# A change to a kernel

A Trainium2 kernel in raw Bass. Each change is traced through the code before it is run; then its result is given, and at the end why.

## The inputs

The reference program's inputs, by name, type and shape:

~~~text
x: float32 [3327, 128]
adj: float32 [3327, 3327]
L0_gnn_W: float32 [128, 128]
L0_gnn_b: float32 [128]
L1_gnn_cmt_weight: float32 [4096, 1]
L1_gnn_W: float32 [128, 128]
L1_gnn_a1: float32 [128, 1]
L1_gnn_a2: float32 [128, 1]
L2_gnn_node_weight: float32 [256, 128]
L2_gnn_node_bias: float32 [128]
L2_gnn_edge_weight: float32 [128, 128]
L2_gnn_edge_bias: float32 [128]
L3_gnn_gat_W: float32 [3, 128, 128]
L3_gnn_gat_a: float32 [3, 256, 1]
L3_gnn_edge_Wih: float32 [384, 128]
L3_gnn_edge_Whh: float32 [384, 128]
L3_gnn_edge_bih: float32 [384]
L3_gnn_edge_bhh: float32 [384]
L3_gnn_node_Wih: float32 [384, 128]
L3_gnn_node_Whh: float32 [384, 128]
L3_gnn_node_bih: float32 [384]
L3_gnn_node_bhh: float32 [384]
~~~

## The kernel

This version passes the check below. Parts that the changes do not touch are left out, as marked.

~~~python
from contextlib import ExitStack
import concourse.bass as bass
from concourse import mybir
from concourse.alu_op_type import AluOpType as ALU
ACT = mybir.ActivationFunctionType
AX = mybir.AxisListType
F32, BF16, F16, F8, I8, I32 = (mybir.dt.float32, mybir.dt.bfloat16, mybir.dt.float16, mybir.dt.float8e4,
                               mybir.dt.int8, mybir.dt.int32)
N, F = 3327, 128
P = 128
TILES = -(-N // P)
NP = TILES * P
GROUPS = TILES // 2
# ... lines 14 to 19 stand in the diff
FAR = -1e30
MAX_WIDTH = 512
# ... lines 22 to 27 stand in the diff
WINDOWS = 14
HW_ = HEADS * WINDOWS
ROUND64 = 1.5 * 2.0 ** 23
SPAN = 40.0
def program(nc, d, out):
    ctx = ExitStack()
    with ctx:
        def sb(name, shape, dt=F32):
            return ctx.enter_context(nc.sbuf_tensor(name, shape, dt))
        def sem(name):
            return ctx.enter_context(nc.semaphore(name))
        x = sb("x", [P, TILES, F])
        y = sb("y", [P, TILES, F])
        xT = sb("xT", [P, NP])
# ... lines 42 to 46 left out
        arena = sb("arena", [P, TILES * NP // 4])
        def piece(space, at, width):
            return space[:, at:at + width]
        pos8 = arena[:].bitcast(F8).rearrange("p (t n) -> p t n", t=TILES)
        E = [piece(arena, k * NP, NP) for k in range(3)]
# ... lines 52 to 55 left out
        UT = shared
        nat = [shared[:], es_flat, xT[:], y[:].rearrange("p t f -> p (t f)")]
        EL = [piece(ring_flat, 0, NP), piece(ring_flat, NP, NP), es_flat, shared[:]]
        rp = xT
        turned_tile = EL[0:2]
        mbc_general = [piece(arena, k * NP, NP) for k in (3, 4)]
        turned_general = piece(arena, 5 * NP, NP)
        x16 = shared[:].bitcast(F16).rearrange("p (t k f) -> p t k f", t=TILES, k=2)
        V = shared[:]
        wh = piece(shared, 0, TILES * P // 2).bitcast(BF16).rearrange("p (t c) -> p t c", t=TILES)
        WH_END = TILES * P // 2
        oh = piece(shared, WH_END, TILES * HW_ // 2).bitcast(BF16).rearrange("p (q c) -> p q c", c=WINDOWS)
        WS = WH_END + TILES * HW_ // 2
        T3, tw, dl, a0 = (piece(shared, WS + k * BT * HW_, BT * HW_) for k in range(4))
        ub = sb("ub", [P, 2, MAX_WIDTH])
        upb = piece(es_flat, 0, 2 * MAX_WIDTH).rearrange("p (a n) -> p a n", a=2)
        unb = piece(es_flat, 16 * F, 2 * MAX_WIDTH).rearrange("p (a n) -> p a n", a=2)
        binned = unb
        bench = sb("bench", [P, 4 * GW])
        stage = piece(bench, 2 * GW, 2 * GW).rearrange("p (a n) -> p a n", a=2)
        w2_diag = piece(bench, 2 * GW, P)
        scaled = piece(bench, 0, 4 * P).rearrange("p (a n) -> p a n", a=4)
        hb4 = piece(bench, 0, BT * F).rearrange("p (a f) -> p a f", a=BT)
        nm16 = piece(bench, 2 * GW, 2 * GW).bitcast(F16).rearrange("p (a n) -> p a n", a=2)[:, :, 0:MAX_WIDTH]
        Q78 = TILES * HEADS
        raw, e_, dd, idx, ctr, tt_, r1, r2, v_ = (piece(bench, k * Q78, Q78) for k in range(9))
        gscr, g6 = (piece(bench, k * 6 * TILES, 6 * TILES).rearrange("p (t r) -> p t r", r=6) for k in range(2))
        hb = sb("hb", [P, 2, F])
        ident = sb("ident", [P, P])
        nid = sb("nid", [P, P])
# ... lines 86 to 91 left out
        W0 = sb("W0", [P, F])
        W1 = sb("W1", [P, F])
        ub_flat = ub[:].rearrange("p a n -> p (a n)")
        W1T = piece(ub_flat, 0, F)
        gWT = piece(ub_flat, F, HEADS * F).rearrange("p (k f) -> p k f", k=HEADS)
        a1 = piece(ub_flat, 4 * F, 2)
# ... lines 98 to 109 left out
        gru = sb("gru", [P, 4, G3])
        gb = sb("gb", [P, 2, 4, F])
        gs = sb("gs", [P, TILES, VR // 2 + 32], BF16)
        b0 = sb("b0", [P, F])
# ... lines 114 to 116 left out
        rs, sd, D, dg, mn, fin, less_gap, rz = (cols[:, k, :] for k in range(8))
# ... lines 118 to 125 left out
        row = sb("row", [1, 4])
        flag = sb("flag", [1, 4], I32)
# ... lines 128 to 141 left out
        ps = ctx.enter_context(nc.psum_tensor("ps", [P, 8, MAX_WIDTH], F32))
# ... lines 143 to 147 left out
        def Z0(par):
            return ps[:, (7, 0)[par], 0:GW].rearrange("p (a f) -> p a f", a=2)
        def GT(par):
            return ps[:, 4 + 2 * par:6 + 2 * par, :]
        V_kept = nc.dram_tensor("V_kept", [P, NP], F32, kind="Internal").ap()
        points_kept = nc.dram_tensor("points_kept", [HEADS, NP], BF16, kind="Internal").ap()
        weights_in = sem("weights_in")
        x_in = sem("x_in")
# ... lines 156 to 162 left out
        wprod = sem("wprod")
        late_prod = sem("late_prod")
        nat_in = [sem(f"nat_in{k}") for k in range(4)]
        nat_used = sem("nat_used")
# ... lines 167 to 172 stand in the diff
        diag_done = sem("diag_done")
        small = sem("small")
        flag_row = sem("flag_row")
        flag_ready = sem("flag_ready")
# ... lines 177 to 179 left out
        sd_done = sem("sd_done")
        D_done = sem("D_done")
        xs_done = sem("xs_done")
        u_done = sem("u_done")
        u_out = sem("u_out")
        z_done = sem("z_done")
        z_out = sem("z_out")
        y_done = sem("y_done")
# ... lines 188 to 297 left out
        late_spaces = [one_space, LateCell(shared[:, NP // 2:NP // 2 + 8 * F], one_space),
                       LateCell(es_flat[:, 16 * F:24 * F], one_space)]
        LATE_AT = [3, 9, 15]
        three_spaces = [Cells(ring_flat[:, 16 * F * n:16 * F * (n + 1)]) for n in range(3)]
        state_weights = gb[:, 1].rearrange("p a f -> p (a f)")
        WEIGHTS_A_TILE, WEIGHTS_PE, WEIGHTS_VE = 4, 8, 9
# ... lines 304 to 309 stand in the diff
        RP_ACT, FIRST = 5, 4
        PARTS = [(0, FIRST * MAX_WIDTH), (FIRST * MAX_WIDTH, NP)]
        MIN_TILES = [t for t in range(TILES) if t not in RELU_TILES]
        PART1, PART2 = 12, 24
# ... lines 314 to 321 left out
        WRITE_AT, ROWS_AT, SPREAD_AT = 6, 8, 18
        POINTS_AT = {6: 1, 10: 2}
        LAST_BANKS = (7, 0, 1, 2, 3, 4, 7)
        def NG(par):
# ... lines 326 to 338 stand in the diff
            eng.wait_ge(flag_ready, which + 1)
            usual = eng.value_load(flag[0:1, which:which + 1], min_val=0, max_val=1)
            with eng.If(usual):
                section(False)
            with eng.Else():
                section(True)
        GL = 18
        def passed(eng, s):
            eng.sem_inc(s, 1)
        def ge(eng, s, value):
            if not isinstance(value, int) or value > 0:
                eng.wait_ge(s, value)
        def tiles_of(b):
            return range(b * BT, min((b + 1) * BT, TILES))
        def by_tile(bank, rows):
            by = ps[:, bank, :].rearrange("p (s q r) -> p q s r", s=BT, q=4)
# ... lines 355 to 361 left out
        def chunks():
            for b, (o_, w) in enumerate(BLOCKS):
                for t in range(TILES):
                    yield b * TILES + t, b, t, o_, w
        @block.sync
        def _(sp):
            early = [(dst, d[name]) for dst, name in ((W0[:], "W0"), (W1[:], "W1"), (W1T, "W1T"), (a1, "a12"))]
            early += [(b0[:], d["b0"].to_broadcast([P, F]))]
            late = [(dst, d[name]) for dst, name in ((W2[:], "W2"), (gW[:], "gW"), (gWT, "gWT"), (ga, "ga"), (gru[:], "gru"))]
            late += [(b2_two[:, 0], d["b2"][0:1].to_broadcast([P, F])), (b2_two[:, 1], d["b2"][1:2].to_broadcast([P, F]))]
            for e in range(2):
                late += [(gb[:, e, 1:4].rearrange("p a f -> p (a f)"), d["gbi"][e:e + 1].to_broadcast([P, G3])),
# ... lines 374 to 396 stand in the diff
            def layer2(general):
                if general:
                    for t in range(TILES):
                        sp.wait_ge(gl_ve, GL * t)
# ... lines 401 to 404 left out
                        sp.dma_start(EL[0], d["adj"][t // 2, :, t % 2]).then_inc(gl_in, 16)
# ... lines 406 to 414 left out
            def kept(negative):
# ... lines 416 to 421 left out
            def spread_points(k):
                sp.dma_start(tops[k], points_kept[k:k + 1].to_broadcast([P, NP])).then_inc(points_in[k], 16)
            for n, b, t, o_, w in chunks():
# ... lines 425 to 429 left out
                if b == SUMS + 2 and t == ROWS_AT:
                    sp.wait_ge(sw_done, NB)
                    sp.dma_start(rows[0], d["adjR"][0]).then_inc(row_in[0], 16)
                    sp.dma_start(row_at(1), d["adjR"][1]).then_inc(row_in[1], 16)
# ... lines 434 to 437 left out
            def heads(general):
# ... lines 439 to 452 left out
                for n in range(2, HEADS * TILES):
                    ge(sp, q_ready, n - 2)
                    sp.dma_start(rows[n % 3], d["adjR"][n % TILES]).then_inc(row_in[n % 3], 16)
# ... lines 456 to 459 left out
            full = N // P
            def write(first, last):
                sp.dma_start(out[first * P:last * P].rearrange("(t p) f -> p t f", p=P), x[:, first:last]).then_inc(out_done, 16)
# ... lines 463 to 473 left out
        def _(pool):
# ... lines 475 to 477 left out
            g_.affine_select(out=ident[:], in_=ones[:], compare_op=ALU.is_equal, fill=0.0, base=0,
                             pattern=[[-1, P]], channel_multiplier=1).then_inc(consts, 1)
# ... lines 480 to 482 left out
            g_.affine_select(out=lone[:], in_=ones[:, 0:1], compare_op=ALU.is_ge, fill=0.0, base=1 - P,
                             pattern=[[0, 1]], channel_multiplier=1).then_inc(consts, 1)
# ... lines 485 to 488 left out
            g_.affine_select(out=selE4[:], in_=selE4[:], compare_op=ALU.is_ge, fill=0.0, base=2,
                             pattern=[[32, 4], [3, 2 * HEADS]], channel_multiplier=-1)
# ... lines 491 to 497 left out
            def layer2(general):
# ... lines 499 to 507 left out
                for k in range(GROUPS):
                    pool.wait_ge(z_out, 2 + GROUPS + k + 1)
                    g_.tensor_tensor(y[:, 2 * k:2 * k + 2], hb4[:, 2 * (k % 2):2 * (k % 2) + 2], x[:, 2 * k:2 * k + 2],
                                     ALU.add).then_inc(y_done, 1)
            either(pool, layer2, 1)
            for b in range(NB):
                pool.wait_ge(ring_free, CHUNKS + R2 + (b + 1) * TILES)
                for t in tiles_of(b):
                    cut = pos8[:, t, t * P:(t + 1) * P]
                    g_.tensor_tensor(cut, cut, nid[:], ALU.mult, saturate=False).then_inc(cut8, 1)
            def negative_pattern(negative):
                if negative:
                    for n, b, t, o_, w in chunks():
                        if t // BT == b:
                            pool.wait_ge(nblock_in[n % 2], (n // 2 + 1) * 16)
                            cut = unb[:, n % 2, (t % BT) * P:(t % BT + 1) * P]
                            g_.tensor_tensor(cut, cut, nid[:], ALU.mult).then_inc(nblock_cut, 1)
            def ring_cuts(blocks):
                for b in blocks:
                    for t in tiles_of(b):
                        pool.wait_ge(ring_in[t % CHUNKS], ring_count(R3, b, t) * 16)
                        cut = ring[:, t % CHUNKS, (t % BT) * P:(t % BT + 1) * P]
                        g_.tensor_tensor(cut, cut, nid[:], ALU.mult).then_inc(cut_ring, 1)
# ... lines 531 to 533 left out
            def heads(general):
                if general:
                    return
                for n in range(HEADS * TILES):
                    t = n % TILES
                    pool.wait_ge(row_in[n % 3], (n // 3 + 1) * 16)
                    cut = row_at(n)[:, t * P:(t + 1) * P]
                    g_.tensor_tensor(cut, cut, nid[:], ALU.mult).then_inc(row_cut, 1)
# ... lines 542 to 547 left out
        def _(act):
            A_ = nc.scalar.activation
            def copy_u(g):
                act.wait_ge(last_block, g // 2 + 1)
                ge(act, z_done, 2 + g - 1)
                A_(ub[:, g % 2, 0:GW], ps_flat[:, g * GW:(g + 1) * GW], ACT.Copy).then_inc(u_out, 1)
            def dot(g):
                act.wait_ge(yw_done, g + 1)
                for t in (2 * g, 2 * g + 1):
                    op = A_(yw[:, t], yw[:, t], ACT.Copy, accum_out=mn[:, t:t + 1])
                op.then_inc(dot_done, 1)
            def roots(n, lo, hi):
                act.wait_ge(mv_done, n + 1)
                A_(std[:, lo:hi], var[:, lo:hi], ACT.Sqrt, bias=epsc[:], scale=1 / F).then_inc(root, 1)
            def turn_copy(n, b, bank, sums=None):
                o_, w = BLOCKS[b]
                act.wait_ge(turned, n + 1)
                if sums is None:
                    A_(xT[:, o_:o_ + w], ps[:, bank, 0:w], ACT.Copy).then_inc(xT_done, 1)
                    return
                real = min(w, N - o_)
                op = A_(xT[:, o_:o_ + real], ps[:, bank, 0:real], ACT.Copy, accum_out=sums[:, b:b + 1])
# ... lines 570 to 582 stand in the diff
                    dot(g - 3)
            roots(0, 0, TILES)
            for g in range(GROUPS - 3, GROUPS):
                dot(g)
            A_(zf[:, 0:1], ones[:, 0:1], ACT.Exp)
            def row_scores(b):
                o_, w = BLOCKS[b]
                act.wait_ge(f1_done, b + 1)
                A_(rp[:, o_:o_ + w], ps[:, b, 0:w], ACT.Relu, bias=spans[:, 0:1]).then_inc(rp_done, 1)
            for b in range(NB):
                turn_copy(b, b, TURN1[b], xs7)
                if b == 2:
                    act.wait_ge(small, GAP_READY)
# ... lines 596 to 601 left out
            def layer2(general):
                if general:
                    for b, (o_, w) in enumerate(BLOCKS):
                        act.wait_ge(gl_mm, b + 1)
                        A_(shared[:, o_:o_ + w], ps[:, b, 0:w], ACT.Copy).then_inc(gl_bc, 1)
                    for t in range(TILES):
                        act.wait_ge(gl_ve, GL * t + 7)
                        A_(EL[0], EL[0], ACT.Exp, bias=zf[:, 1:2], accum_out=zf[:, 0:1]).then_inc(gl_ac, 1)
                        act.wait_ge(gl_pe, 9 * t + 8)
                        A_(ub[:, 0, 0:P], ps[:, 7, 0:P], ACT.Copy).then_inc(gl_ac, 1)
                    return
                for t in range(TILES):
                    if t in RELU_TILES:
# ... lines 615 to 618 left out
                        A_(EL[t % 4], rp[:], ACT.Relu, scale=-1.0, bias=gap[:, t:t + 1]).then_inc(relu1, 1)
                        act.wait_ge(relu1, RELU_TILES.index(t) + 1)
                        A_(EL[t % 4], EL[t % 4], ACT.Exp, scale=1 - ALPHA, bias=less_gap[:, t:t + 1]).then_inc(exp1, 1)
                    elif t == 0:
                        for n, (lo, hi) in enumerate(PARTS):
                            act.wait_ge(low1_part, n + 1)
                            A_(EL[0][:, lo:hi], EL[0][:, lo:hi], ACT.Exp, scale=ALPHA - 1, bias=faint[:, 0:1]).then_inc(exp1_part, 1)
                    else:
                        act.wait_ge(low1, MIN_TILES.index(t))
                        A_(EL[t % 4], EL[t % 4], ACT.Exp, scale=ALPHA - 1, bias=faint[:, t:t + 1]).then_inc(exp1, 1)
# ... lines 629 to 635 left out
                act.wait_ge(small, XSB_READY)
# ... lines 637 to 652 left out
            for b, (o_, w) in enumerate(BLOCKS):
                par = b % 2
# ... lines 655 to 770 left out
            def node():
                def node_tanh(g):
# ... lines 773 to 775 left out
                    A_(three_spaces[g % 3].pre, NG(g % 2)[:, :, F:G3], ACT.Tanh, scale=0.5).then_inc(th_done, 1)
                def node_cand(g):
                    gru_cand(GROUPS + g, three_spaces[g % 3])
                for g in range(GROUPS):
                    act.wait_ge(u7_done, g + 1)
                    ge(act, g3_done, GROUPS + g - 1)
                    A_(ub[:, g % 2, 0:GW], NU(g % 2), ACT.Copy, scale=1.0 / HEADS).then_inc(u7_out, 1)
# ... lines 783 to 790 left out
                act.wait_ge(small, OUT_READY)
                for t in range(OUT_VE, TILES):
                    A_(x[:, t], y[:, t], ACT.Identity, scale=rstd[:, t:t + 1], bias=diff[:, t:t + 1]).then_inc(x_rest, 1)
# ... lines 794 to 798 left out
        def _(pe):
            mm = nc.tensor.matmul
            pe.sem_inc(z_done, 2)
            pe.wait_ge(consts, CONSTS)
            def weight_products():
                pe.wait_ge(weights_in, W_EARLY)
                mm(ps[:, 7, 0:2], lhsT=W1T, rhs=a1, start=True, stop=True)
                mm(ps[:, 7, P:2 * P], lhsT=lone[:].to_broadcast([P, P]), rhs=W1[:], start=True, stop=True).then_inc(wprod, 1)
            def spread_w2():
                pe.wait_ge(small, DIAG_READY)
                mm(ps[:, 7, 3 * P:4 * P], lhsT=ones[:], rhs=w2_diag, start=True, stop=True).then_inc(w2_spread, 1)
            def product(seq, g, par, w, Z):
                pe.wait_ge(u_out, seq * GROUPS + g + 1)
                pe.wait_ge(z_out, seq * GROUPS + g + (2 if is_(g, 0) else 1))
                for tt in range(2):
                    last = mm(Z(par)[:, tt], lhsT=ub[:, par, tt * P:(tt + 1) * P], rhs=w, start=True, stop=True)
                last.then_inc(z_done, 1)
            def turn(first, before, banks):
                for b, (o_, w) in enumerate(BLOCKS):
                    pe.wait_ge(x_done, first + (o_ + w) // P)
                    if b >= len(banks):
                        pe.wait_ge(xT_done, before + b + 1 - len(banks))
# ... lines 821 to 852 stand in the diff
                mm(ps[:, b, 0:w], lhsT=w12[:, 0:1].to_broadcast([P, P]), rhs=xT[:, o_:o_ + w], start=True, stop=True).then_inc(f1_done, 1)
            for b, (o_, w) in enumerate(BLOCKS):
                pe.wait_ge(x_done, (o_ + w) // P)
                if 3 <= b < NB - 1:
                    pe.wait_ge(xT_done, b - 2)
                for q in range(w // P):
                    last = nc.tensor.transpose(ps[:, TURN1[b], q * P:(q + 1) * P], x[:, o_ // P + q], ident[:])
                last.then_inc(turned, 1)
                if b == 1:
                    pe.wait_ge(small, FM_READY)
                    nc.tensor.transpose(ps[0:2, 7, P:2 * P], fm, ident[:]).then_inc(span_turned, 1)
                if b == 2:
                    pe.wait_ge(small, FR_READY)
                    mm(ps[:, 7, 2 * P:2 * P + 2], lhsT=ones[0:2, :], rhs=fr[:, 2:4], start=True, stop=True).then_inc(span_spread, 1)
# ... lines 867 to 869 left out
            def layer2(general):
                if general:
                    pe.wait_ge(gl_pre, 1)
                    mm(ps[:, 7, 0:P], lhsT=ones[:], rhs=hb[:, 0], start=True, stop=True).then_inc(gl_row, 1)
# ... lines 874 to 880 left out
                    for t in range(TILES):
# ... lines 882 to 894 left out
                        mm(ps[:, 7, P:2 * P], lhsT=ub[:, 0, 0:P], rhs=W1[:], start=True, stop=True).then_inc(gl_pe, 1)
                    pe.wait_ge(gl_ve, GL * TILES)
                    pe.sem_inc(z_done, GROUPS)
# ... lines 898 to 911 left out
                for k in range(GROUPS):
                    last = max(k // 2, k - 1 if k < NB else 0, NB - 1 if k == GROUPS - 1 else 0)
                    pe.wait_ge(ut1, last // 2 + 1)
# ... lines 915 to 928 left out
            def after_layer2(negative):
                def layer3(negative):
                    def product3(b):
# ... lines 932 to 939 left out
                        for tt, t in enumerate(tiles_of(b)):
                            for k, (u, w) in enumerate(parts):
                                last = mm(ps[:, 6 + b % 2, tt * P:(tt + 1) * P], lhsT=u[:, b % 2, tt * P:(tt + 1) * P],
                                          rhs=W2[:, w], start=(k == 0), stop=(k == len(parts) - 1))
                        last.then_inc(z2_done, 1)
                    for n, b, t, o_, w in chunks():
                        par = b % 2
# ... lines 947 to 957 left out
                        first, final = t == 0, t == TILES - 1
# ... lines 959 to 973 left out
                def gate_products(k, u, cut, xcut):
                    ge(pe, g_out, k - 1)
                    par = k % 2
                    for tt in range(2):
# ... lines 978 to 982 left out
                        last = mm(gt[:, F:G3], lhsT=ut, rhs=gru[:, 0, 0:2 * F], start=False, stop=True)
# ... lines 984 to 1053 left out
                def window_sums(b):
# ... lines 1055 to 1059 left out
                    for t in range(TILES):
                        last = mm(ps[:, b % 2, 0:w], lhsT=wh[:, t], rhs=pos8[:, t, o_:o_ + w], start=(t == 0),
                                  stop=(t == TILES - 1))
                    last.then_inc(sw_done, 1)
                def turn_sums(b):
                    pe.wait_ge(sw_out, b + 1)
                    ge(pe, win_done, b - 1)
                    for tt, t in enumerate(tiles_of(b)):
                        last = nc.tensor.transpose(ps[:, 2 + b % 2, tt * P:(tt + 1) * P], binned[:, b % 2, tt * P:(tt + 1) * P], ident[:])
# ... lines 1069 to 1091 left out
                def heads(general):
                    if general:
# ... lines 1094 to 1096 left out
                        for k in range(HEADS):
# ... lines 1098 to 1105 left out
                            with pe.Fori(0, GROUPS) as g:
                                for tt in range(2):
                                    i = k * TILES + g * 2 + tt
                                    pe.wait_ge(fb_ve, i * 18 + 11)
                                    for b in range(NB):
                                        for q, t in enumerate(tiles_of(b)):
                                            last = nc.tensor.transpose(ps[:, b, q * P:(q + 1) * P], E[1][:, t * P:(t + 1) * P], ident[:])
                                        last.then_inc(fb_pe, 1)
                                    pe.wait_ge(fb_ve, i * 18 + 18)
                                    for t in range(TILES):
                                        last = mm(ps[:, 7, 0:P], lhsT=x[:, t], rhs=turned_general[:, t * P:(t + 1) * P], start=(t == 0),
# ... lines 1117 to 1121 left out
                    def head_product(k, b, bank):
# ... lines 1123 to 1125 left out
                        for tt, t in enumerate(tiles_of(b)):
                            last = mm(ps[:, bank, tt * P:(tt + 1) * P], lhsT=UT[:, t * P:(t + 1) * P], rhs=gW[:, k], start=True,
                                      stop=True)
                        last.then_inc(zh_done, 1)
                    for k in range(HEADS):
                        for t in range(TILES):
                            n = k * TILES + t
                            pe.wait_ge(q_ready, n + 1)
                            for b, (o_, w) in enumerate(BLOCKS):
# ... lines 1135 to 1143 left out
                                last = mm(ps[:, b, 0:w], lhsT=x[:, t], rhs=E[n % 3][:, o_:o_ + w], start=(t == 0), stop=(t == TILES - 1))
                            last.then_inc(row_used, 1)
# ... lines 1146 to 1149 left out
                def node():
                    def node_gates(g):
# ... lines 1152 to 1158 left out
                        for tt in range(2):
# ... lines 1160 to 1163 left out
                            last = mm(gt[:, F:4 * F], lhsT=ut, rhs=gru[:, 2], start=False, stop=True)
                        last.then_inc(g3_done, 1)
                    for g in range(GROUPS):
# ... lines 1167 to 1169 left out
                        for tt in range(2):
                            last = nc.tensor.transpose(NU(g % 2)[:, tt * P:(tt + 1) * P], es[:, g * 2 + tt], ident[:])
                        last.then_inc(u7_done, 1)
# ... lines 1173 to 1184 left out
        def _(ve):
            v = nc.vector
            steps = [0]
            def step(ins):
                ins.then_inc(small, 1)
                steps[0] += 1
                ve.wait_ge(small, steps[0])
# ... lines 1192 to 1198 stand in the diff
                step(v.tensor_copy(w12[:], ps[:, 7, 0:2]))
                step(v.tensor_scalar(w2_diag, ident[:], w12[:, 1:2], None, ALU.mult))
                check(steps[0], DIAG_READY)
                step(v.tensor_tensor(W1x[:, 0:F], W1[:], ps[:, 7, P:2 * P], ALU.subtract))
                step(v.tensor_copy(W1x[:, F:F + 1], lone[:]))
                step(v.tensor_reduce(selE[:], selE4[:].rearrange("p a q -> p q a"), AX.X, ALU.add))
            def late_steps():
# ... lines 1206 to 1209 left out
                step(v.tensor_tensor(gru[:, 3], gru[:, 3], ps[:, 6, P:P + G3], ALU.subtract))
# ... lines 1211 to 1215 left out
                step(v.scalar_tensor_tensor(state_weights[:, 0:G3], state_weights[:, 0:G3], lone[:], gru[:, 3], ALU.mult, ALU.add))
                step(v.tensor_scalar(state_weights[:, G3:], state_weights[:, G3:], lone[:], None, ALU.mult))
                step(v.tensor_scalar(others[:], lone[:], -1.0, 1.0, ALU.mult, ALU.add))
                step(v.tensor_copy(ident16, ident[:]))
                check(steps[0], LATE_READY)
            def w2_steps():
# ... lines 1222 to 1224 left out
                step(v.tensor_reduce(w2_sum, w2_row, AX.X, ALU.add))
                step(v.tensor_scalar(w2_sum, w2_sum, -1.0, None, ALU.mult))
            def tile(a, t):
                return a[:, bass.ds(t, 1)].rearrange("p o f -> p (o f)")
            def column(a, t):
# ... lines 1230 to 1267 stand in the diff
                    op = v.bn_stats(stats[:, 2 * g + tt], y[:, 2 * g + tt])
                op.then_inc(st_done, 1)
            def variances(groups_done, lo, hi):
                ve.wait_ge(st_done, groups_done)
# ... lines 1272 to 1289 left out
            def split_x(c):
                cut = slice(2 * c, 2 * c + 2)
                ve.wait_ge(x_done, TILES + 2 * c + 2)
                v.tensor_copy(x16[:, cut, 0], x[:, cut]).then_inc(x16_done, 1)
                ve.wait_ge(x16_done, 2 * c + 1)
                v.tensor_tensor(x16[:, cut, 1], x[:, cut], x16[:, cut, 0], ALU.subtract).then_inc(x16_done, 1)
            def column_scores(t):
# ... lines 1297 to 1307 left out
                if t == 9:
                    ve.wait_ge(span_turned, 1)
                    step(v.tensor_reduce(fr[:, 0:1], ps[0:2, 7, P:2 * P], AX.X, ALU.max))
                if t == 10:
                    step(v.tensor_scalar(fr[:, 2:4], ident[0:2, 0:2], fr[:, 0:1], None, ALU.mult))
# ... lines 1313 to 1316 left out
                if t == 16:
                    v.tensor_scalar(flag[0:1, 1:2], spans[0:1, 0:1], spans[0:1, 1:2], SPAN, ALU.add, ALU.is_le).then_inc(flag_ready, 1)
                    step(v.tensor_scalar(gap, nf2, spans[:, 0:1], None, ALU.add))
                    check(steps[0], GAP_READY)
                if t == 17:
                    v.tensor_scalar(faint, gap, -ALPHA, None, ALU.mult)
                    step(v.tensor_scalar(less_gap, gap, -1.0, None, ALU.mult))
                    check(steps[0], BACK_READY)
            def finish0(g):
                ve.wait_ge(z_done, 2 + g + 1)
                for tt in range(2):
                    op = v.scalar_tensor_tensor(hb4[:, g % 2 * 2 + tt], Z0(g % 2)[:, tt], D[:, 2 * g + tt:2 * g + tt + 1], b0[:], ALU.mult, ALU.add)
                op.then_inc(z_out, 1)
                if g:
                    statistics0(g - 1)
                ve.wait_ge(z_out, 2 + g + 1)
                v.scalar_tensor_tensor(y[:, 2 * g:2 * g + 2], hb4[:, g % 2 * 2:g % 2 * 2 + 2], 0.0, x[:, 2 * g:2 * g + 2],
                                       ALU.max, ALU.add).then_inc(y_done, 1)
            for g in range(GROUPS):
                finish0(g)
            statistics0(GROUPS - 1)
            variances(GROUPS, 0, TILES)
            inverse_roots(0, 0, TILES)
            for t in range(TILES):
                norm_tile(t)
                column_scores(t)
            def faint_row():
                ve.wait_ge(xT_done, NB)
                step(v.tensor_reduce(xsb, xs7, AX.X, ALU.add))
# ... lines 1346 to 1349 left out
            def scores_rest():
                for b, (o_, w) in enumerate(BLOCKS):
# ... lines 1352 to 1354 left out
            def layer2(general):
                if general:
                    scores_rest()
                    n_, first = [0], [0]
                    def pre(ins):
                        ins.then_inc(gl_pre, 1)
                        first[0] += 1
                        ve.wait_ge(gl_pre, first[0])
# ... lines 1363 to 1391 left out
                    ve.sem_inc(small, XSB_READY - BACK_READY)
                    ve.sem_inc(z_out, GROUPS)
                    ve.sem_inc(y_done, GROUPS)
# ... lines 1395 to 1818 left out
MIN_READY = 10
# ... lines 1820 to 1844 left out
    adj = np.pad(get("adj"), ((0, pad), (0, pad)))
# ... lines 1846 to 1876 left out
~~~

## The check

Each version is built for the chip and then run in the instruction-level simulator with its race detector on. The run must end, and the outputs must be finite and agree with the reference within bounds. A version can fail by a data race, a semaphore race, a deadlock, NaN or inf, wrong values, a read of memory that it has not written, or a refusal by the build. The simulator fills memory that was never written with NaN and refuses most reads of bytes that still belong to an earlier tile.

## Change 1, to the kernel above

~~~diff
--- before.py
+++ after.py
@@ -14,6 +14,13 @@
 GW = 2 * P
 CHUNKS = GROUPS
 CW = 2 * GW
+TURNED = 6
+PLAIN = TILES - TURNED
+SC = TURNED * P
+MC = NP - SC
+PITCH = NP // 4
+NAT_STEPS = 24
+BIG = 3e38
 HEADS = 3
 ALPHA = 0.2
 EPS = 1e-5
@@ -22,6 +29,7 @@
 BLOCKS = [(o, min(MAX_WIDTH, NP - o)) for o in range(0, NP, MAX_WIDTH)]
 NB = len(BLOCKS)
 BT = MAX_WIDTH // P
+HALF = 3 * MAX_WIDTH
 G3 = 3 * F
 VR = 6 * HEADS
 WIN = 128.0
@@ -167,6 +175,10 @@
         pos_done = sem("pos_done")
         tile_in = [sem("tile_in0"), sem("tile_in1")]
         tile_used = sem("tile_used")
+        rows_turned = sem("rows_turned")
+        last_half = sem("last_half")
+        strip_act = sem("strip_act")
+        strip_ve = sem("strip_ve")
         last_block = sem("last_block")
         summed = sem("summed")
         diag_prod = sem("diag_prod")
@@ -304,6 +316,30 @@
         OUT_VE, OUT_MID = 14, 20
         CONSTS = 6 + 2 * WINDOWS
         W_EARLY, W_LATE = 16 * 5, 16 * 13
+        gru_flat = gru[:].rearrange("p a f -> p (a f)")
+        arena_rows = arena[:].rearrange("p (t w) -> p t w", t=TILES)
+        def strip(t):
+            return piece(gru_flat, 0, SC) if t == 0 else piece(arena, (t - 1) * PITCH, SC)
+        CUTS = [list(range(t, min(t + 4, TILES))) for t in range(1, TILES, 4)]
+        CUTS[-1].append(0)
+        CUT_ACT, CUT_VE = (0, 2, 4), (1, 3, 5, 6)
+        def cut_bank(n, q):
+            return (n * len(CUTS) + q) % 8
+        def cut_copied(eng, c):
+            n, q = divmod(c, len(CUTS))
+            if q in CUT_ACT:
+                eng.wait_ge(strip_act, n * len(CUT_ACT) + CUT_ACT.index(q) + 1)
+            else:
+                eng.wait_ge(strip_ve, n * len(CUT_VE) + CUT_VE.index(q) + 1)
+        def strip_parts(n, q):
+            at = (TURNED - 1 - n) * P
+            full = [t for t in CUTS[q] if t]
+            source = ps[:, cut_bank(n, q), :].rearrange("p (a f) -> p a f", f=P)
+            yield arena_rows[:, full[0] - 1:full[-1], at:at + P], source[:, 0:len(full)]
+            if len(full) < len(CUTS[q]):
+                yield strip(0)[:, at:at + P], source[:, len(full)]
+        def scanned_until(s):
+            return min(TILES, TURNED + max(0, (s + 1) * PLAIN // NAT_STEPS))
         R2 = 0
         R3 = R2 + NB * TILES
         RELU_TILES = list(range(2, TILES, 3))
@@ -326,13 +362,6 @@
             return ps[:, 2 * par:2 * par + 2, :]
         def NU(par):
             return ps[:, 5 + par, 0:GW]
-        def groups(eng, body):
-            body(0, 0, 0)
-            body(1, 1, 0)
-            with eng.Fori(0, (GROUPS - 3) // 2) as i:
-                body(i * 2 + 2, 0, i + 1)
-                body(i * 2 + 3, 1, i + 1)
-            body(GROUPS - 1, 0, GROUPS // 2)
         def is_(g, k):
             return isinstance(g, int) and g == k
         def either(eng, section, which):
@@ -374,23 +403,36 @@
                          (stage[:, e], d["gbh"][e:e + 1, F:].to_broadcast([P, 2 * F])),
                          (gb[:, e, 0], d["gbh"][e:e + 1, 0:F].to_broadcast([P, F]))]
             assert 16 * len(early) == W_EARLY and 16 * len(late) == W_LATE
-            def nat_load(t):
-                if t >= 4:
-                    sp.wait_ge(nat_used, t - 3)
-                sp.dma_start(nat[t % 4], d["adj"][t // 2, :, t % 2]).then_inc(nat_in[t % 4], 16)
+            def nat_load(n):
+                if n >= 4:
+                    sp.wait_ge(nat_used, n - 3)
+                    sp.wait_ge(rows_turned, min(n - 3, TURNED) * len(CUTS))
+                t = TILES - 1 - n
+                sp.dma_start(nat[n % 4], d["adj"][t // 2, :, t % 2]).then_inc(nat_in[n % 4], 16)
+            def tile_load(s):
+                cut = HALF if s == TILES - 1 else MC
+                sp.dma_start(turned_tile[s % 2][:, 0:cut], d["adjR"][TILES - 1 - s, :, 0:cut]).then_inc(tile_in[s % 2], 16)
+                if cut < MC:
+                    sp.dma_start(turned_tile[s % 2][:, cut:MC], d["adjR"][TILES - 1 - s, :, cut:MC]).then_inc(last_half, 16)
             sp.sem_inc(ring_free, CHUNKS)
-            nat_load(0)
+            for n in range(4):
+                nat_load(n)
             sp.dma_start(x[:], d["x"]).then_inc(x_in, 16)
-            nat_load(1)
-            for t in range(TILES):
-                for dst, src in early[WEIGHTS_A_TILE * t:WEIGHTS_A_TILE * (t + 1)]:
+            tile_load(0)
+            nat_load(4)
+            nat_load(5)
+            tile_load(1)
+            loaded = TURNED
+            for s in range(TILES):
+                if s >= 2:
+                    sp.wait_ge(tile_used, s - 1)
+                    sp.wait_ge(pos_done, s - 1)
+                    tile_load(s)
+                while loaded < min(TILES, scanned_until(s - 2) + 4):
+                    nat_load(loaded)
+                    loaded += 1
+                for dst, src in early[WEIGHTS_A_TILE * (s - 2):WEIGHTS_A_TILE * (s - 1)] if s >= 2 else []:
                     sp.dma_start(dst, src).then_inc(weights_in, 16)
-                if t >= 2:
-                    sp.wait_ge(tile_used, t - 1)
-                    sp.wait_ge(pos_done, t - 1)
-                sp.dma_start(turned_tile[t % 2], d["adjR"][t]).then_inc(tile_in[t % 2], 16)
-                if t + 2 < TILES:
-                    nat_load(t + 2)
             sp.wait_ge(z_done, 2 + GROUPS)
             for dst, src in late:
                 sp.dma_start(dst, src).then_inc(late_in, 16)
@@ -570,13 +612,24 @@
                 if real < w:
                     op = A_(xT[:, o_ + real:o_ + w], ps[:, bank, real:w], ACT.Copy)
                 op.then_inc(xT_done, 1)
-            for t in range(TILES):
-                act.wait_ge(nat_in[t % 4], (t // 4 + 1) * 16)
-                if t == 0:
+            def row_sums(n):
+                t = TILES - 1 - n
+                act.wait_ge(nat_in[n % 4], (n // 4 + 1) * 16)
+                if n == 0:
                     act.wait_ge(consts, 1)
-                A_(nat[t % 4], nat[t % 4], ACT.Copy, accum_out=rs[:, t:t + 1]).then_inc(summed, 1)
-                act.wait_ge(summed, t + 1)
+                A_(nat[n % 4], nat[n % 4], ACT.Copy, accum_out=rs[:, t:t + 1]).then_inc(summed, 1)
+                act.wait_ge(summed, n + 1)
                 A_(sd[:, t:t + 1], rs[:, t:t + 1], ACT.Sqrt, bias=ones[:, 0:1]).then_inc(sd_done, 1)
+            def strip_copies(n):
+                for q in CUT_ACT:
+                    act.wait_ge(rows_turned, n * len(CUTS) + q + 1)
+                    for dst, src in strip_parts(n, q):
+                        op = A_(dst, src, ACT.Copy)
+                    op.then_inc(strip_act, 1)
+            for n in range(TILES):
+                row_sums(n)
+                if 1 <= n <= TURNED:
+                    strip_copies(n - 1)
             for g in range(GROUPS):
                 copy_u(g)
                 if g >= 3:
@@ -821,32 +874,55 @@
                     for q in range(w // P):
                         last = nc.tensor.transpose(ps[:, banks[b % len(banks)], q * P:(q + 1) * P], x[:, o_ // P + q], ident[:])
                     last.then_inc(turned, 1)
-            for t in range(TILES):
-                if t == WEIGHTS_PE:
+            def turn_rows(n):
+                pe.wait_ge(summed, n + 1)
+                for q, tiles in enumerate(CUTS):
+                    c = n * len(CUTS) + q
+                    if c >= 8:
+                        cut_copied(pe, c - 8)
+                    for k, t in enumerate(tiles):
+                        last = nc.tensor.transpose(ps[:, cut_bank(n, q), k * P:(k + 1) * P], nat[n % 4][:, t * P:(t + 1) * P], ident[:])
+                    last.then_inc(rows_turned, 1)
+            for n in range(TURNED):
+                turn_rows(n)
+            pe.wait_ge(strip_act, TURNED * len(CUT_ACT))
+            pe.wait_ge(strip_ve, TURNED * len(CUT_VE))
+            for s in range(TILES):
+                t = TILES - 1 - s
+                first, final = s == 0, s == TILES - 1
+                if s == WEIGHTS_PE:
                     weight_products()
-                if t == WEIGHTS_VE + 3:
+                if s == WEIGHTS_VE + 3:
                     spread_w2()
-                pe.wait_ge(xs_done, t + 1)
-                pe.wait_ge(tile_in[t % 2], (t // 2 + 1) * 16)
-                for b, (o_, w) in enumerate(BLOCKS):
+                pe.wait_ge(xs_done, s + 1)
+                if final:
+                    pe.wait_ge(small, MIN_READY)
+                    mm(ps[0:1, 7, 2 * P:3 * P], lhsT=fin[:, 0:1], rhs=ident[:], start=True, stop=True).then_inc(flag_row, 1)
+                for b in (0, 1, 2, 3, 4, 5, 6) if final else (5, 6, 0, 1, 2, 3, 4):
+                    o_, w = BLOCKS[b]
                     at = t % BT * P
                     def itself():
-                        mm(ps[:, b, at:at + P], lhsT=scaled[:, t % 4], rhs=ident[:], start=False, stop=False)
-                    if t and t // BT == b:
+                        mm(ps[:, b, at:at + P], lhsT=scaled[:, s % 4], rhs=ident[:], start=False, stop=False)
+                    if b == 0:
+                        pe.wait_ge(tile_in[s % 2], (s // 2 + 1) * 16)
+                    if final and o_ == HALF:
+                        pe.wait_ge(last_half, 16)
+                    if not first and t // BT == b:
                         itself()
-                    op = mm(ps[:, b, 0:w], lhsT=scaled[:, t % 4], rhs=turned_tile[t % 2][:, o_:o_ + w], start=(t == 0),
-                            stop=(t == TILES - 1))
-                    if t == TILES - 1:
+                    moving = strip(t)[:, o_ - MC:o_ - MC + w] if o_ >= MC else turned_tile[s % 2][:, o_:o_ + w]
+                    op = mm(ps[:, b, 0:w], lhsT=scaled[:, s % 4], rhs=moving, start=first, stop=final)
+                    if final:
                         op.then_inc(last_block, 1)
-                    elif b == NB - 1:
+                    elif b == 4:
                         op.then_inc(tile_used, 1)
-                    if t == 0 and b == 0:
+                    if first and t // BT == b:
                         itself()
-                    if t == TILES - 1 and b == NB - 3:
-                        pe.wait_ge(small, MIN_READY)
-                        mm(ps[0:1, 7, 2 * P:3 * P], lhsT=fin[:, 0:1], rhs=ident[:], start=True, stop=True).then_inc(flag_row, 1)
-            pe.wait_ge(flag_ready, 1)
-            groups(pe, lambda g, par, n: product(0, g, par, W0[:], Z0))
+                    if final and b:
+                        if b == 1:
+                            pe.wait_ge(flag_ready, 1)
+                        product(0, b - 1, (b - 1) % 2, W0[:], Z0)
+            for g in range(NB - 1, GROUPS):
+                product(0, g, g % 2, W0[:], Z0)
             def spread_f1(b):
                 o_, w = BLOCKS[b]
                 pe.wait_ge(xT_done, b + 1)
@@ -1192,7 +1268,6 @@
             ve.sem_inc(z_out, 2)
             step(v.memset(epsc[:], EPS))
             ve.wait_ge(consts, CONSTS)
-            ve.wait_ge(x_in, 16)
             def weight_steps():
                 ve.wait_ge(weights_in, W_EARLY)
                 ve.wait_ge(wprod, 1)
@@ -1230,38 +1305,69 @@
                 return a[:, bass.ds(t, 1)]
             def column2(a, g):
                 return a[:, bass.ds(g * 2, 2)]
-            def scan(t):
-                ve.wait_ge(sd_done, t + 1)
+            def scale(s):
+                t = TILES - 1 - s
+                ve.wait_ge(sd_done, s + 1)
                 v.reciprocal(D[:, t:t + 1], sd[:, t:t + 1]).then_inc(D_done, 1)
-                ve.wait_ge(D_done, t + 1)
-                if t >= 4:
-                    ve.wait_ge(tile_used, t - 3)
-                v.tensor_scalar(scaled[:, t % 4], x[:, t], D[:, t:t + 1], None, ALU.mult).then_inc(xs_done, 1)
-                ve.wait_ge(summed, t + 1)
-                ge(ve, diag_done, t)
-                v.tensor_reduce(mn[:, t:t + 1], nat[t % 4], AX.X, ALU.min)
-                v.tensor_tensor(hb[:, 0], nat[t % 4][:, t * P:(t + 1) * P], ident[:], ALU.mult).then_inc(nat_used, 1)
-                ve.wait_ge(nat_used, t + 1)
+                ve.wait_ge(D_done, s + 1)
+                if s >= 4:
+                    ve.wait_ge(tile_used, s - 3)
+                v.tensor_scalar(scaled[:, s % 4], x[:, t], D[:, t:t + 1], None, ALU.mult).then_inc(xs_done, 1)
+            def scan(n):
+                t = TILES - 1 - n
+                ve.wait_ge(summed, n + 1)
+                ge(ve, diag_done, n)
+                kept = pos8[:, TILES - 1] if n < TURNED else nat[n % 4]
+                v.tensor_scalar(kept, nat[n % 4], -BIG, BIG, ALU.max, ALU.min, accum_out=mn[:, t:t + 1], saturate=False)
+                v.tensor_tensor(hb[:, 0], nat[n % 4][:, t * P:(t + 1) * P], ident[:], ALU.mult).then_inc(nat_used, 1)
+                ve.wait_ge(nat_used, n + 1)
                 v.tensor_reduce(dg[:, t:t + 1], hb[:, 0], AX.X, ALU.add).then_inc(diag_done, 1)
-            def pattern(t):
-                ve.wait_ge(tile_in[t % 2], (t // 2 + 1) * 16)
-                v.tensor_scalar(pos8[:, t], turned_tile[t % 2], 0.0, None, ALU.is_gt, saturate=False).then_inc(pos_done, 1)
-            scan(0)
-            for t in range(TILES):
-                if t + 1 < TILES:
-                    scan(t + 1)
-                pattern(t)
-                if t == WEIGHTS_VE:
+            def strip_copies(n):
+                for q in CUT_VE:
+                    ve.wait_ge(rows_turned, n * len(CUTS) + q + 1)
+                    for dst, src in strip_parts(n, q):
+                        op = v.tensor_copy(dst, src)
+                    op.then_inc(strip_ve, 1)
+            def pattern(s):
+                t = TILES - 1 - s
+                ge(ve, tile_used, s)
+                if s == TILES - 1:
+                    ve.wait_ge(flag_row, 1)
+                    step(v.tensor_reduce(row[0:1, 0:1], ps[0:1, 7, 2 * P:3 * P], AX.X, ALU.min))
+                    v.tensor_scalar(flag[0:1, 0:1], row[0:1, 0:1], 0.0, None, ALU.is_ge).then_inc(flag_ready, 1)
+                if s == 0:
+                    ve.wait_ge(strip_act, TURNED * len(CUT_ACT))
+                    ve.wait_ge(strip_ve, TURNED * len(CUT_VE))
+                v.tensor_scalar(pos8[:, t, MC:], strip(t), 0.0, None, ALU.is_gt, saturate=False)
+                ve.wait_ge(tile_in[s % 2], (s // 2 + 1) * 16)
+                cut = HALF if s == TILES - 1 else MC
+                op = v.tensor_scalar(pos8[:, t, 0:cut], turned_tile[s % 2][:, 0:cut], 0.0, None, ALU.is_gt, saturate=False)
+                if cut < MC:
+                    ve.wait_ge(last_half, 16)
+                    op = v.tensor_scalar(pos8[:, t, cut:MC], turned_tile[s % 2][:, cut:MC], 0.0, None, ALU.is_gt, saturate=False)
+                op.then_inc(pos_done, 1)
+            for n in range(TURNED):
+                scan(n)
+                if n:
+                    strip_copies(n - 1)
+            strip_copies(TURNED - 1)
+            ve.wait_ge(x_in, 16)
+            for s in range(4):
+                scale(s)
+            for s in range(TILES):
+                if 4 <= s + 1 < TILES:
+                    scale(s + 1)
+                for n in range(scanned_until(s - 1), scanned_until(s)):
+                    scan(n)
+                pattern(s)
+                if s == WEIGHTS_VE:
                     weight_steps()
-                if t == WEIGHTS_VE + 4:
+                if s == WEIGHTS_VE + 4:
                     w2_steps()
-                if t == TILES - 2:
+                if s == TILES - 2:
                     ve.wait_ge(diag_done, TILES)
                     step(v.tensor_reduce(fin[:, 0:1], mn[:, :], AX.X, ALU.min))
                     check(steps[0], MIN_READY)
-            ve.wait_ge(flag_row, 1)
-            step(v.tensor_reduce(row[0:1, 0:1], ps[0:1, 7, 2 * P:3 * P], AX.X, ALU.min))
-            v.tensor_scalar(flag[0:1, 0:1], row[0:1, 0:1], 0.0, None, ALU.is_ge).then_inc(flag_ready, 1)
             def statistics0(g):
                 ve.wait_ge(y_done, g + 1)
                 for tt in range(2):
~~~

### Trace

1. Hunks in order.
 - Constants: TURNED=6, PLAIN=20, SC=768, MC=2560, PITCH=832, HALF=1536. TILES=26, NP=3328, NB=7.
 - Four new semaphores: `rows_turned`, `last_half`, `strip_act`, `strip_ve`.
 - Helpers: `strip(t)` in `arena` or `gru_flat`, `CUTS`, `cut_bank`, `scanned_until`; `groups` is removed.
 - SP: new load order, tiles taken from 25 down, only columns 0..2559 of `adjR` loaded, the last tile split at 1536.
 - ACT: `row_sums` plus `strip_copies`.
 - PE: `turn_rows` transposes into rotating banks, block order 5,6,0..4 before the last step and 0..6 in it, products woven into the last step.
 - VE: `x_in` wait moved; `scale`, `scan`, `strip_copies` and `pattern` rewritten. `scan` now writes a full-width output `kept`.

2. Strip geometry. `adj` tile R=25-n, block t, is transposed and stored at column (5-n)*128 of `strip(t)`, which stands for column MC+(5-n)*128 = R*128. Reads `strip(t)[:, o_ - MC:...]` for b=5 give 0..511 and for b=6 give 512..767. CUTS starts at 1,5,9,13,17,21,25, and the last list becomes [25,0]. `arena_rows[:, full[0]-1:full[-1]]` matches (t-1)*832. Every strip word that is read has been copied.

3. Does `pos8` overwrite strips too early? `pos8[:, t]` is words t*832..t*832+831, where `strip(t+1)` lies. Pattern s=1 (t=24) overwrites `strip(25)`; its `ge(ve, tile_used, s)` requires one PE step. Blocks 5 and 6 come before block 4, which increments `tile_used`, so PE has read the strip. At s=25, `tile_used` ≥ 25 covers steps 0..24. VE's own read of the strip came in the previous pattern. `strip(0)` in `gru` is replaced only after `z_done` ≥ 15, which needs VE's finishes after the last pattern. `pos8[:, 25]`, the scratch of scans 0..5, starts at word 20800, while the strips end at 24*832+768=20736: disjoint.

4. Turning banks. c=7n+q goes to bank c%8. From c=8 on, PE waits for the copy of c-8. For c=8 that is (0,0), `strip_act` ≥ 1; c=14 waits for c=6, `strip_ve` ≥ 4; c=41 waits for c=33=(4,5), `strip_ve` ≥ 19. All match the order of increments. Before the first accumulation PE waits `strip_act` 18 and `strip_ve` 24, which frees every bank.

5. Deadlock at the start? `nat_load(4)` needs `nat_used` 1 and `rows_turned` 7. turn_rows(0) needs no copies. turn_rows(1) needs the copy of c=0, which ACT makes after `row_sums(1)`; nat 1 is among the four unconditional loads. `nat_load(5)` needs 14, satisfied by the copies of strip 0, made after `row_sums(1)` and `scan(1)`. `nat_load(6)` needs 21 and not the last strip's copies. No cycle there.

6. Middle and end. `scanned_until`: s=0 gives 6, s=1 gives 7, s=24 gives 26. VE at step s calls `scale(s+1)`, needing nat s+1. SP at step s+1 waits for pattern s-1, then has loaded n < scanned_until(s-1)+4; at s=24 that is capped at 26, n=25 included. In general s+2 ≤ 10+floor(5s/6) holds up to 24. `diag_done` 26 at s=24 is met before MIN_READY, which PE's last step waits for. `pattern(25)` needs `tile_used` 25 and `flag_row`, both issued before PE waits on `flag_ready`. The path is free.

7. Products in the final step. Z0 uses bank 7 for even g and bank 0 for odd g. g=0 follows `flag_ready` 1, incremented after VE's read of bank 7. g=1 waits `u_out` 2, so both halves of bank 0 have been read. g=2 waits `z_out` 3, from `finish0(0)` after pattern 25. copy_u(5) needs `last_block` 3 and dot(1), whose inputs follow product 1. The removed `groups` waits are carried by `product` itself. Closed.

8. DMA semaphores. `tile_in[s%2]` has one transfer in flight: load s follows `tile_used` and `pos_done` s-1. `last_half` has a single user. `nat_in` reuse follows `nat_used` n-3, which lies behind the consumer's wait. Thresholds are full multiples of 16.

9. `x_in` moved: the first VE read of `x` is in `scale(0)`, after the wait. `weights_in` still totals five loads: four at s=2, one at s=3.

10. `scan`, n<6: `kept = pos8[:, TILES - 1]`, while PE still reads nat. The output lies apart from nat; the next scan reuses it after `ge(ve, diag_done, n)`. The following multiply reads nat, last written by ACT and covered by `summed`. Clean.

11. `scan`, n≥6: `kept = nat[n % 4]`. Take n=6: t=19, `nat[2]` is `xT`. The code issues `v.tensor_scalar(kept, nat[n % 4], -BIG, BIG, ALU.max, ALU.min, accum_out=mn...)`, which writes all 3328 columns in place. The very next VE instruction is `v.tensor_tensor(hb[:, 0], nat[n % 4][:, t * P:(t + 1) * P], ident[:], ALU.mult)`, reading columns 2432..2559 of the same buffer. Is there a wait between them? The first has no `then_inc`, and no `ve.wait_ge` stands between. `summed` and `diag_done` are waited for before the writer; `nat_used` is incremented by the reader. Before the change the first instruction was a `tensor_reduce` writing only `mn`, so no dependency existed.

12. Does VE's queue order cover that? The Trainium skill's VectorE page says the DRAIN does not make a same-engine read-after-write safe, and that a reader directly behind its writer was measured reading the tail stale. The adjacent code agrees: `ve.wait_ge(nat_used, n + 1)` separates the write of `hb` from its reduce, and `ve.wait_ge(D_done, s + 1)` separates the reciprocal from its use. No accumulator wait or held rule is stated that replaces a semaphore here. The clamp rewrites the same finite values, so numbers would hardly change; the accesses remain unordered. At n=25, t=0 the same pair recurs.

13. Is `mn` affected? Its reader waits `diag_done` 26, incremented behind it. With op1 = min the accumulator should be a row minimum; the Trainium skill does not say which op folds it.

14. Weighing: layout, banks, semaphores and liveness close. The unordered pair in `scan` appears on every run, first at n=6, and the race detector is expected to report it before any output is compared. The remaining doubt is whether the detector counts consecutive instructions on one engine; the kernel's habit of waiting suggests it does. Forecast: a data race on `nat[2]`.

Verdict before the run: it fails with a data race (chance of passing: 24 in 100).

### Result

The version failed with a data race.

~~~text
RaceCondition: Single-core race (core 0)
READ(xT) without proper synchronization with prior op WRITE(xT) which is DVE instruction #60, but this READ is only synchronized with DVE instructions through #56.
Prior Instruction I-13036 : DVE TensorScalarPtr wait:S[diag_done]>=6 out=[dt.float32@xT_set:[[3328, 128], [1, 3328]], dt.float32@cols_set+123:[[416, 128], [1, 1]]] in=[dt.float32@xT_set:[[3328, 128], [1, 3328]], -300000000000000000000000000000000000000, 300000000000000000000000000000000000000] op0=AluOpType.max reverse0=False op1=AluOpType.min reverse1=False apply_transpose=False is_tensor_scalar_addr=False is_scalar_tensor_tensor=False is_tensor_tensor_scan=False negate_second_output=False 
Current Instruction I-13037 : DVE TensorTensor out=[dt.float32@hb_set:[[256, 128], [1, 128]]] in=[dt.float32@xT_set+2432:[[3328, 128], [1, 128]], dt.float32@ident_set:[[128, 128], [1, 128]]] op=AluOpType.mult  update:S[nat_used]++1
~~~

## Trying a fix

Step 11 found it: I-13036 is the clamp of scan 6, writing `xT` in place (`nat[2]`), and I-13037 the multiply reading columns from 2432. That read is synchronized only through DVE #56, while the writer is #60. The multiply can go first, with its `nat_used` wait before the clamp.

~~~diff
--- before.py
+++ after.py
@@ -406,5 +406,5 @@
             def nat_load(n):
                 if n >= 4:
-                    sp.wait_ge(nat_used, n - 3)
+                    sp.wait_ge(diag_done, n - 3)
                     sp.wait_ge(rows_turned, min(n - 3, TURNED) * len(CUTS))
                 t = TILES - 1 - n
@@ -1319,7 +1319,7 @@
                 ge(ve, diag_done, n)
                 kept = pos8[:, TILES - 1] if n < TURNED else nat[n % 4]
-                v.tensor_scalar(kept, nat[n % 4], -BIG, BIG, ALU.max, ALU.min, accum_out=mn[:, t:t + 1], saturate=False)
                 v.tensor_tensor(hb[:, 0], nat[n % 4][:, t * P:(t + 1) * P], ident[:], ALU.mult).then_inc(nat_used, 1)
                 ve.wait_ge(nat_used, n + 1)
+                v.tensor_scalar(kept, nat[n % 4], -BIG, BIG, ALU.max, ALU.min, accum_out=mn[:, t:t + 1], saturate=False)
                 v.tensor_reduce(dg[:, t:t + 1], hb[:, 0], AX.X, ALU.add).then_inc(diag_done, 1)
             def strip_copies(n):
~~~

The multiply now reads what ACT left, and the clamp waits for `nat_used` n + 1 before it writes. The reload waits for `diag_done` n - 3, raised by the reduce behind the clamp, so it cannot overtake the clamp. No semaphore is added, and both counts stay at one per scan. The first scans need nothing new, so no cycle arises. The remaining risk is a fault that scan 6 hid in the strips or the final step, or a left-out use of `nat_used`. Chance of passing: 82 in 100.

The patched version failed with a data race.

~~~text
RaceCondition: Single-core race (core 0)
WRITE(bench) without proper synchronization with prior op READ(bench) which is PE instruction #369, but this WRITE is only synchronized with PE instructions through #365.
Prior Instruction I-4073 :  PE Matmult wait:S[last_half]>=16 out=[dt.float32@ps_set+1536:[[4096, 128], [1, 512]]] in=[dt.float32@ring_set+4864:[[6656, 128], [1, 512]], dt.float32@bench_set+128:[[1024, 128], [1, 128]]] start_tensor_calc=False stop_tensor_calc=True tile_size=(128, 128) tile_position=(0, 0)  update:S[last_block]++1
[cut]
~~~

### A second try, on top of the first

The first fault is gone and another that it hid shows. The prior PE #369 is the block 3 matmul of s = 25: `ring` offset 4864 is 3328 + 1536, and `bench` offset 128 is `scaled[:, 1]`. The writer is cut; likely it is `finish0(0)`, whose `hb4[:, 1]` is the same 128 words. The change's `product(0, b - 1, ...)` runs after block 1, so its `z_done` (likely #365) releases `finish0(0)` while blocks 2 to 6 still read `scaled[:, 1]`. `finish0(2)` would repeat this before blocks 4 and 5. A repair can part `scaled` from `hb4` and keep the woven products. `w2_diag`, printed as read only at s = 12, can trade places with it; `stage`, which then overlays `scaled`, is loaded only after `z_done` 15.

~~~diff
--- before.py
+++ after.py
@@ -82,6 +82,6 @@
         bench = sb("bench", [P, 4 * GW])
         stage = piece(bench, 2 * GW, 2 * GW).rearrange("p (a n) -> p a n", a=2)
-        w2_diag = piece(bench, 2 * GW, P)
-        scaled = piece(bench, 0, 4 * P).rearrange("p (a n) -> p a n", a=4)
+        w2_diag = piece(bench, 0, P)
+        scaled = piece(bench, 2 * GW, 4 * P).rearrange("p (a n) -> p a n", a=4)
         hb4 = piece(bench, 0, BT * F).rearrange("p (a f) -> p a f", a=BT)
         nm16 = piece(bench, 2 * GW, 2 * GW).bitcast(F16).rearrange("p (a n) -> p a n", a=2)[:, :, 0:MAX_WIDTH]
~~~

`scaled` now fills words 512 to 1023 of `bench` and `hb4` words 0 to 511, so `finish0` no longer touches what the last step reads. `w2_diag` lies in words 0 to 127, written at s = 9 and read at s = 12, before any `hb4` write. No space or count is added. The risk is another buffer that the early finishes reach, such as `yw`, whose place is left out, or a left-out user of the upper half of `bench`. Chance of passing: 76 in 100.

The patched version passed the check.

The pass confirms both repairs for the check, though not on a chip. The patch cures both faults: the clamp follows the multiply, and `scaled` no longer shares words with `hb4`. Nothing of the change is given up, but the reload waits for one reduce more.

"while blocks 2 to 6 still read `scaled[:, 1]`" is false of 4 to 6: product 2, issued before them, waits for `finish0(0)`. None of the three hunks was tested alone in a passing version.

## Why change 1 failed

The deciding rule is the check's: a read behind a write on the same engine needs a wait that covers the write, or an explicit drain between them. The Trainium skill's VectorE page says why queue order is not enough: the DRAIN does not make such a read safe. The first kernel's `tensor_reduce` only read `nat`, so queue order had nothing to protect.

The second fault breaks another rule: a buffer that two uses share may be overwritten only if the write is ordered behind its last reader, here by a wait that covers it. In the first kernel `pe.wait_ge(flag_ready, 1)` and all products stood behind the last accumulation, so every `z_done` covered its reads of `scaled`.

By the code, the clamp's pair should not hurt a chip on finite data within ±3e38. The clamp returns the same fp32 values, so old and new bytes agree. The columns read at n=6 also end 768 short of the written row's end, away from the tail measured stale. Chip behaviour was not run.

On a chip. Only the checker objects to this; by the code and the pages no harm to the result on a chip follows (not run).

The trace in hindsight. The forecast was right. Steps 11 and 12 decided it and hold. The result settles step 14's doubt whether neighbours on one engine count.

Step 14's "layout, banks, semaphores and liveness close" is false, and step 7's "Closed" missed that `hb4` and `scaled` were both `bench` words 0 to 511. Step 7 followed the products' banks and counts, but not what their consumer `finish0` writes. The first try's run reported a race on `bench` once the clamp was ordered. Its message names the reader and is cut before the writer, so `finish0(0)` as the writer is inferred from the code.

Blocks 2 and 3 were unordered against the write of `finish0(0)`. Blocks 4 to 6 come behind it, because product 2 waits for `z_out` 3, so by the code they read the overwritten slot 1. That second fault concerns the sums, apart from the clamp's pair; no run compared those values.

To carry over. When a reduction that only read a buffer becomes an instruction that also writes it in place, check each later reader, those on the same engine included, for a wait that covers the write. When products move ahead of an accumulation's end, check what their consumers write against operands still being read.
